# A change to a kernel

A Trainium2 kernel in raw Bass. Each change is traced through the code before it is run; then its result is given, and at the end why.

## The inputs

From the reference program:

~~~python
kernel_name = 'mk_macaron_d1_jaxref_r8_5e2197'
~~~

The reference program's inputs, by name, type and shape:

~~~text
L0_attn_x: float32 [2, 512, 256]
L0_attn_wq: float32 [2048, 256]
L0_attn_wk: float32 [512, 256]
L0_attn_wv: float32 [512, 256]
L0_attn_wo: float32 [256, 2048]
L0_ffn_gate_w: float32 [32, 256]
L0_ffn_Wg: float32 [32, 256, 96]
L0_ffn_Wu: float32 [32, 256, 96]
L0_ffn_Wd: float32 [32, 96, 256]
L0_ffn_cWg: float32 [16, 256, 128]
L0_ffn_cWu: float32 [16, 256, 128]
L0_ffn_cWd: float32 [16, 128, 256]
~~~

## The kernel

This version passes the check below. Parts that the changes do not touch are left out, as marked.

~~~python
import numpy as np
import concourse.bass as bass
from concourse import mybir
from contextlib import ExitStack
P = 128
B, S, D = 2, 512, 256
T = B * S
TT = T // P
SB = S // P
KD = D // P
H, HKV, DH = 16, 4, 128
GROUPS = H // HKV
# ... lines 13 to 28 left out
QUAD_AT = [SEQ.index(E + q) for q in range(SLOT_TILES - E)]
XG, YB, ZB = 4, 4, 6
LAG = 8
HALF = S // 2
# ... lines 33 to 35 left out
def macaron_kernel(nc, x_in, gate, w_exp, w_ch, w_down, w_up_piece, w_down_piece, wq, wk, wv, wo, decay, key_decay, cos, sin, ident, tri, iotas, iota16, out):
# ... lines 37 to 42 left out
    with ctx:
        def sb(name, shape, dt=f32):
            return ctx.enter_context(nc.sbuf_tensor(name, shape, dt))
        def sem(name):
            return ctx.enter_context(nc.semaphore(name))
# ... lines 48 to 55 left out
        xn_sb = sb("xn_sb", [P, TT, D])
        shared = sb("shared", [P, 8 * S + KD * T])
        xnT = shared[:, 8 * S:].rearrange("p (k t) -> p k t", k=KD)
        ident_sb = sb("ident_sb", [P, P])
# ... lines 60 to 98 left out
        slot_r = sb("slot_r", [P, TOP_K, TT], f16)
        grains_up = sb("grains_up", [1, 1], i32)
        n_quads = sb("n_quads", [1, 1], i32)
        grain_ge = sb("grain_ge", [GRAINS, E])
        grain_e = sb("grain_e", [GRAINS, 1])
        grain_e_sb = sb("grain_e_sb", [1, GRAINS], i32)
        ids = sb("ids", [P, QW], i32)
        ids_sum = sb("ids_sum", [P, QW])
        dest_k = sb("dest_k", [P, QW])
        dest_empty = sb("dest_empty", [P, QW])
        dest = sb("dest", [P, QW], i32)
        rot = sb("rot", [P, 2, S])
        cos_sb, sin_sb = rot[:, 0, :], rot[:, 1, :]
        wkv_sb = sb("wkv_sb", [P, 2, KD, DH])
        wk_sb, wv_sb = wkv_sb[:, 0, :, :], wkv_sb[:, 1, :, :]
        wq_all = sb("wq_all", [P, 2, KD, DH])
        wq_sb = [wq_all[:, u, :, :] for u in range(2)]
        wo_all = sb("wo_all", [P, 2, D])
        wo_sb = [wo_all[:, u, :] for u in range(2)]
        decay_all = sb("decay_all", [P, 2, S])
        decay_sb = [decay_all[:, u, :] for u in range(2)]
        rope = shared[:, 4 * S:8 * S].rearrange("p (a s) -> p a s", s=S)
# ... lines 121 to 131 stand in the diff
        key_decay_sb = sb("key_decay_sb", [P, 2 * H])
        oT_all = sb("oT_all", [P, 2 * S])
        oT = [oT_all[:, u * S:(u + 1) * S] for u in range(2)]
        with nc.sbuf_tensor("w_exp_sb", [P, E * EXP_COLS], f32) as w_exp_sb:
# ... lines 136 to 145 stand in the diff
        room = room[:, 2 * KD * T:]
        oT_hi, oT_lo = [[room[:, (2 * a + u) * S:(2 * a + u + 1) * S] for u in range(2)] for a in range(2)]
        room = room[:, 4 * S:]
        w_whole = {("q", u): wq_all[:, u, :, :].rearrange("p k n -> p (k n)") for u in range(2)}
        w_whole |= {("o", u): wo_sb[u] for u in range(2)}
        w_whole |= {("k", 0): wkv_sb[:, 0, :, :].rearrange("p k n -> p (k n)")}
        w_hi, w_lo = [{key: room[:, (a + 5 * b) * D:(a + 5 * b + 1) * D] for a, key in enumerate(w_whole)} for b in range(2)]
        chosen = probs_all[:, 0:TT * TOP_K * E].rearrange("p (t k e) -> p t k e", t=TT, k=TOP_K)
        xg = [decay_all[:, u // 2, (u % 2) * D:(u % 2 + 1) * D] for u in range(XG)]
        xgT = [oT_all[:, u * D:(u + 1) * D].rearrange("p (k t) -> p k t", k=KD) for u in range(2)]
        silu_g = [rot[:, 0, u * WI:(u + 1) * WI] for u in range(2)]
        act = [rot[:, 1, u * WI:(u + 1) * WI] for u in range(2)]
        actT = [wkv_sb[:, u, :, :] for u in range(2)]
        y_sb = [probs_all[:, u * D:(u + 1) * D] for u in range(YB)]
        z_rooms = [kqT[:, 0:2, :].rearrange("p a s -> p (a s)"), kqT[:, 2:4, :].rearrange("p a s -> p (a s)"),
                   rope[:, 0:2, :].rearrange("p a s -> p (a s)"), rope[:, 2:4, :].rearrange("p a s -> p (a s)"),
                   oT_all[:, :], probs_all[:, 0:TOP_K * D]]
        z_sb = [room.rearrange("p (k d) -> p k d", d=D) for room in z_rooms]
        up_piece = [shared[:, j * UP_COLS:(j + 1) * UP_COLS] for j in range(4)]
        down_piece = [shared[:, 4 * UP_COLS + j * DOWN_COLS:4 * UP_COLS + (j + 1) * DOWN_COLS] for j in range(4)]
        hot_r = rope[:, :, :].rearrange("p a s -> p (a s)").bitcast(f16).rearrange("p (k r t) -> p k r t", r=P, t=TT)
        hot_q = v_all[:, :].bitcast(f16).rearrange("p (k q t) -> p k q t", q=QW, t=TT)
        slot_pick = oT_all[:, :].rearrange("p (t k e) -> p t k e", t=TT, k=TOP_K)
        dest_hot = kqT[:, 0, 0:TOP_K * QW].rearrange("p (k q) -> p k q", q=QW)
        bank = [ctx.enter_context(nc.psum_tensor(f"bank{i}", [P, 512], f32)) for i in range(8)]
        xT_ps = [bank[0], bank[1]]
        logit_ps = [bank[2 + i % 6] for i in range(TT)]
        rank_ps, ids_ps, grain_ps = bank[3], bank[5], bank[6]
        h_ps, aT_ps, y_ps = [bank[2], bank[3]], [bank[4], bank[5]], [bank[6], bank[7]]
        o_ps, sc_ps = bank[1], [bank[2], bank[3]]
        res_ps = [bank[4 + i // 2][:, (i % 2) * D:(i % 2 + 1) * D] for i in range(TT)]
# ... lines 177 to 181 left out
        xn_ready, xnT_mm, xnT_copied = sem("xn_ready"), sem("xnT_mm"), sem("xnT_copied")
# ... lines 183 to 190 left out
        w_split_hi, w_split, xnT_split, o_split = sem("w_split_hi"), sem("w_split"), sem("xnT_split"), sem("o_split")
# ... lines 192 to 205 left out
        kv_in, wq_in, wo_in, decay_in = sem("kv_in"), sems("wq_in", 2), sems("wo_in", 2), sems("decay_in", 2)
        kv_copied = sem("kv_copied")
        idle_ready = sem("idle_ready")
        proj_mm, rope_read, roped = sem("proj_mm"), sem("rope_read"), sem("roped")
        scores_mm, masked = sem("scores_mm"), sems("masked", 2)
        v_scaled, q_scaled = sem("v_scaled"), sem("q_scaled")
        pv_mm, o_copied, wo_mm = sem("pv_mm"), sem("o_copied"), sem("wo_mm")
# ... lines 213 to 216 left out
            return n % buffers, n // buffers
        def uses(l, t, s, buffers):
            return (l * SLOT_TILES + t - s + buffers - 1) // buffers
        def skip(eng, l, t, rings):
            for ring in rings:
                for s, signal in enumerate(ring):
                    eng.wait_ge(signal, uses(l, t, s, len(ring)))
                    left = uses(l + 1, 0, s, len(ring)) - uses(l, t, s, len(ring))
                    if left:
                        eng.sem_inc(signal, left)
        def quads_used(eng, l):
            eng.wait_ge(used_ready, l + 1)
            return eng.value_load(n_quads[0:1, 0:1], min_val=0, max_val=SLOT_TILES - E)
        def further_quads(eng, quads, alone, done, t=MIN_TILES):
            if t >= SLOT_TILES:
                done(SLOT_TILES)
                return
            end = min(t + GROUP, SLOT_TILES)
            with eng.If(quads <= t - E):
                done(t)
            with eng.Else():
# ... lines 238 to 261 stand in the diff
            return (kind, 0 if kind == "k" else n % 2)
        split_order = [key for n in range(-1, UNITS) for key in splits(n)]
        order = projections(-1, None)
        for n in range(UNITS):
# ... lines 266 to 272 stand in the diff
            for i in range(TT):
                n = l * TT + i
                if between and i == ZB:
                    between()
                if n >= ZB:
                    sp.wait_ge(x_done, n - ZB + 1)
                sp.dma_start(z_sb[n % ZB], z_dram[l][i * P * TOP_K:(i + 1) * P * TOP_K, :]
                             .rearrange("(p k) d -> p k d", k=TOP_K)).then_inc(z_in[n % ZB], 16)
        def piece_experts(engine, q):
            _, es = nc.values_load_multi_w_load_instructions(
                grain_e_sb[0:1, 4 * q:4 * q + 4], engines=(engine,), min_val=0, max_val=E - 1,
                skip_runtime_bounds_check_because="clamped to E - 1")
            return es
        def stage_up(eng, l, q, es, signal):
            if q >= 1:
                s, n = slot_of(l, QUAD_AT[q - 1])
                eng.wait_ge(h_mm[s], n + 1)
            for j in range(4):
                eng.dma_start(up_piece[j], w_up_piece[bass.ds(es[j], 1), :, :].rearrange("e p n -> p (e n)")).then_inc(signal, 16)
        def stage_down(eng, l, q, es, signal):
            if q >= 1:
# ... lines 294 to 301 left out
                es = piece_experts(mybir.EngineType.SP, q)
                stage_up(sp, l, q, es, up_staged[l])
                stage_down(sp, l, q, es, down_staged[l])
        @block.sync
        def _(sp):
            for i in range(TT):
                sp.dma_start(x_sb[:, i, :], x_in[i * P:(i + 1) * P, :]).then_inc(x_loaded[i], 16)
                if i == 1:
                    sp.dma_start(ident_sb[:], ident[:, :]).then_inc(gate_in, 16)
                    sp.dma_start(gate_sb[:], gate[:, :, :]).then_inc(gate_in, 16)
            sp.dma_start(tri_sb[:], tri[:, :, :]).then_inc(const_in, 16)
            sp.dma_start(iota16_sb[:], iota16[:, :, :]).then_inc(const_in, 16)
            sp.dma_start(iotas_sb[:], iotas[:, :]).then_inc(const_in, 16)
            sp.dma_start(key_decay_sb[:], key_decay[:, :]).then_inc(const_in, 16)
            def load_chunk(c):
                sp.dma_start(w_exp_sb[:, 2 * c * EXP_COLS:2 * (c + 1) * EXP_COLS].rearrange("p (e n) -> p e n", e=2), w_exp[2 * c:2 * c + 2, :, :].rearrange("e p n -> p e n")).then_inc(w_in[c], 16)
                sp.dma_start(w_ch_sb[:, c * CH_COLS:(c + 1) * CH_COLS], w_ch[c, :, :]).then_inc(w_in[c], 16)
                sp.dma_start(w_down_sb[:, c * 2 * D:(c + 1) * 2 * D].rearrange("p (e n) -> p e n", e=2), w_down[2 * c:2 * c + 2, :, :].rearrange("e p n -> p e n")).then_inc(w_in[c], 16)
            for c in range(NCH):
                if c >= NCH - BEHIND:
                    sp.wait_ge(xg_ready[0][max(0, c - (NCH - XG))], 16)
# ... lines 323 to 354 stand in the diff
                             w_exp[2 * c:2 * c + 2, :, :].rearrange("e p n -> p e n")).then_inc(w_reloaded, 16)
            stage_quads(sp, 1)
            load_results(sp, 1)
            for i in range(TT):
                sp.wait_ge(x_done, TT + i + 1)
                sp.dma_start(out[i * P:(i + 1) * P, :], x_sb[:, i, :]).then_inc(out_stored, 16)
            sp.wait_ge(out_stored, 16 * TT)
        def split_lo(pool, key):
            buffer = split_buffer(key)
            pool.wait_ge(w_split_hi, split_order.index(key) + 1)
            nc.gpsimd.tensor_tensor(w_lo[buffer], w_whole[buffer], w_hi[buffer].bitcast(f32),
                                    ALU.subtract).then_inc(w_split, 1)
        def moe_pool(pool, l):
            pool.wait_ge(xn_stored[l], 16 * TT)
            pool.wait_ge(ids_ready, l + 1)
            def gather(t):
                s, n = slot_of(l, t, XG)
                pool.wait_ge(xg_used[s], n)
                pool.indirect_dma_start(out=xg[s], out_offset=None, in_=xn_dram[l][:, :],
                                        in_offset=bass.IndirectOffsetOnAxis(ap=ids[:, SEQ[t]:SEQ[t] + 1], axis=0)
                                        ).then_inc(xg_ready[l][t % XG], 16)
# ... lines 376 to 398 left out
            tiles(0, MIN_TILES)
            quads = quads_used(pool, l)
            for t in range(MIN_TILES - LAG, MIN_TILES):
                scatter(t)
            further_quads(pool, quads, alone, done)
            lag = 0 if l else 5
            for i in range(TT + lag):
                n = l * TT + i
                if i < TT:
                    pool.wait_ge(z_scaled, n + 1)
                    nc.gpsimd.tensor_tensor(x_sb[:, i, :], x_sb[:, i, :], z_sb[n % ZB][:, TOP_K - 1, :], ALU.add).then_inc(x_part, 1)
                if l == 0 and i == TT - 1:
                    for key in splits(-1):
                        split_lo(pool, key)
                if l == 0 and i >= lag:
                    pool.wait_ge(xnT_copied, TT + i - lag + 1)
                    cols = slice((i - lag) * P, (i - lag + 1) * P)
                    nc.gpsimd.tensor_tensor(xnT_lo[:, :, cols], xnT[:, :, cols], xnT_hi[:, :, cols].bitcast(f32),
                                            ALU.subtract).then_inc(xnT_split, 1)
        @block.gpsimd
        def _(pool):
# ... lines 420 to 443 stand in the diff
                        add_rotated(p)
                if n >= 0:
                    for key in splits(n):
                        split_lo(pool, key)
                    for p in projections(n, "behind"):
                        if p in rotated:
                            add_rotated(p)
            moe_pool(pool, 1)
        def split_hi(act_e, key):
            kind, n = key
            if kind == "k":
                act_e.wait_ge(kv_in, (n + 1) * 32)
            else:
                act_e.wait_ge({"q": wq_in, "o": wo_in}[kind][n % 2], (n // 2 + 1) * 16)
# ... lines 458 to 482 stand in the diff
            n = l * TT + i
            act_e.wait_ge(z_in[n % ZB], 16 * (n // ZB + 1))
            z = z_sb[n % ZB][:, TOP_K - 1, :]
            nc.scalar.activation(z, z, ACT.Copy, scale=wgt[:, i, TOP_K - 1:TOP_K]).then_inc(z_scaled, 1)
        def norm_act(act_e, s, beside=None):
            def transposed(i):
                n = s * TT + i
                if s != 1:
                    act_e.wait_ge(xn_ready, n + 1)
                    act_e.dma_start(xn_dram[s // 2][i * P:(i + 1) * P, :], xn_sb[:, i, :]).then_inc(xn_stored[s // 2], 16)
                act_e.wait_ge(xnT_mm, n + 1)
                rows = xT_ps[n % 2][:, 0:D].rearrange("p (k t) -> p k t", k=KD)
                ins = nc.scalar.activation(xnT[:, :, i * P:(i + 1) * P], rows, ACT.Copy)
                if s == 1:
                    ins = nc.scalar.activation(xnT_hi[:, :, i * P:(i + 1) * P], rows, ACT.Copy)
                ins.then_inc(xnT_copied, 1)
            if s >= 1:
                nc.scalar.activation(table_warm[:, s:s + 1], ones_e[:, s:s + 1], ACT.Sqrt)
            if s == 1:
                for i in range(3):
                    scale_results(act_e, 0, i)
            for i in range(TT):
# ... lines 505 to 514 left out
                if s == 1 and i == TT - 3:
                    for key in splits(-1):
                        split_hi(act_e, key)
            for i in range(TT - lag, TT):
                transposed(i)
        def moe_act(act_e, l, beside=None):
# ... lines 521 to 528 left out
            def results_out(t):
                s, n = slot_of(l, t)
                act_e.wait_ge(y_mm[s], n + 1)
                y, _ = slot_of(l, t, YB)
                if t >= YB:
                    act_e.wait_ge(y_scattered[l][t % YB], t // YB * 16)
                nc.scalar.activation(y_sb[y], y_ps[s][:, 0:D], ACT.Copy).then_inc(y_copied, 1)
            def tiles(a, b):
                for t in range(a, b):
                    silu(t)
                    if t >= 2:
                        results_out(t - 2)
            def alone(t):
                silu(t)
                results_out(t)
            def done(t):
                skip(act_e, l, t, [silu_ready, [y_copied]])
            tiles(0, MIN_TILES)
            quads = quads_used(act_e, l)
            results_out(MIN_TILES - 2)
            results_out(MIN_TILES - 1)
            further_quads(act_e, quads, alone, done)
        @block.scalar
# ... lines 552 to 563 stand in the diff
                    scale_values(act_e, n + 1)
                for key in splits(n):
                    split_hi(act_e, key)
                for p in projections(n, "behind"):
                    if p in copied:
                        copy_projected(act_e, p)
                if n == UNITS - 1:
                    for i in range(SB):
                        residual_out(i)
                act_e.wait_ge(pv_mm, n + 1)
                if n >= 2:
                    act_e.wait_ge(wo_mm, n - 1)
                nc.scalar.activation(oT_hi[n % 2], o_ps[:, :], ACT.Copy).then_inc(o_copied, 1)
            def last_residuals():
                for i in range(SB, TT):
                    residual_out(i)
            moe_act(act_e, 1, last_residuals)
            for i in range(TT):
                scale_results(act_e, 1, i)
        def norm_dve(dve, tick, s, beside=None):
            done = {}
            def after(key):
                if key in done:
                    dve.wait_ge(dve_step, done[key])
# ... lines 588 to 628 left out
        def normalise(dve, s, i):
# ... lines 630 to 635 left out
            nc.vector.tensor_scalar(xn_sb[:, i, :], x_sb[:, i, :], mv[:, i, 0:1], rstd[:, i:i + 1],
                                    ALU.subtract, ALU.mult).then_inc(xn_ready, 1)
        def route_dve(dve, tick, link, l):
# ... lines 639 to 667 left out
            link(nc.vector.tensor_tensor_scan(grains_incl[:], ones_e[:], grains[:], 0.0, ALU.mult, ALU.add))
# ... lines 669 to 671 left out
            link(nc.vector.tensor_scalar(moved[:], grains_excl[:], float(GRAIN), float((E - 1) * P), ALU.mult, ALU.add))
            link(nc.vector.scalar_tensor_tensor(slot_moved[:], rank, float(P), moved[:].unsqueeze(1).broadcast_to([P, TT, E]),
                                                ALU.is_ge, ALU.mult))
            link(nc.vector.tensor_tensor(slot_te[:], rank, slot_moved[:], ALU.add))
            link(nc.vector.tensor_tensor(slot_pick, chosen, slot_te[:].unsqueeze(2).broadcast_to([P, TT, TOP_K, E]),
                                         ALU.mult))
# ... lines 678 to 684 left out
            for k in range(TOP_K):
# ... lines 686 to 690 left out
                nc.vector.tensor_tensor(hot_q[:, k, :, :], hot_q[:, k, :, :], tok16[:].unsqueeze(1).broadcast_to([P, QW, TT]),
                                        ALU.mult).then_inc(hot_q_ready, 1)
# ... lines 693 to 700 left out
            link(nc.vector.scalar_tensor_tensor(dest_hot, ids4, 0.0, iota_k.unsqueeze(2).broadcast_to([P, TOP_K, QW]),
                                                ALU.is_gt, ALU.mult))
            nc.vector.scalar_tensor_tensor(dest_empty[:], ids_sum[:], 0.0, dump, ALU.is_equal, ALU.mult)
            link(nc.vector.tensor_reduce(dest_k[:], dest_hot.rearrange("p k q -> p q k"), AX.X, ALU.add))
            link(nc.vector.scalar_tensor_tensor(dest_k[:], ids_sum[:], float(TOP_K), dest_k[:], ALU.mult, ALU.add))
# ... lines 706 to 709 left out
            link(nc.vector.scalar_tensor_tensor(wgt[:], top_exp[:], 0.5, top_sum[:].unsqueeze(2).broadcast_to([P, TT, TOP_K]),
                                                ALU.mult, ALU.mult))
# ... lines 712 to 716 left out
        def experts_dve(dve, l):
# ... lines 718 to 729 left out
            def product(t):
# ... lines 731 to 733 left out
                nc.vector.tensor_tensor(act[s][:, 0:MI], silu_g[s][:, 0:MI], h_ps[s][:, WI:WI + MI], ALU.mult)
                nc.vector.scalar_tensor_tensor(act[s][:, MI:WI], silu_g[s][:, MI:WI], SMALL_SCALE,
                                               h_ps[s][:, WI + MI:2 * WI], ALU.mult, ALU.mult).then_inc(act_ready[s], 1)
# ... lines 737 to 752 left out
            product(MIN_TILES - 1)
            hidden_in(MIN_TILES - 1)
            further_quads(dve, quads, alone, done)
        def combine(dve, l, i, k):
            n = l * TT + i
            if k == 0:
                dve.wait_ge(x_part, n + 1)
            return nc.vector.scalar_tensor_tensor(x_sb[:, i, :], z_sb[n % ZB][:, k, :], wgt[:, i, k:k + 1], x_sb[:, i, :],
                                                  ALU.mult, ALU.add)
        def attention_dve(dve):
            dve.wait_ge(const_in, 16 * (N_CONST + 2))
            def rotate(p):
                if p not in rotated:
                    return
                r = rotated.index(p)
                dve.wait_ge(proj_mm, order.index(p) + 1)
                if r >= 2:
                    dve.wait_ge(roped, r - 1)
                h = DH // 2
                ps = proj_bank[order.index(p)]
                nc.vector.tensor_tensor(rope_a[r % 2], ps[:, :], cos_sb, ALU.mult)
# ... lines 774 to 786 stand in the diff
            def split_output(n):
                dve.wait_ge(o_copied, n + 1)
# ... lines 789 to 797 stand in the diff
                mask(n, 0)
                for p in projections(n, "scores"):
                    rotate(p)
                mask(n, 1)
                for p in projections(n, "behind"):
                    rotate(p)
            return lambda: split_output(UNITS - 1)
        @block.vector
        def _(dve):
            chain = [0]
            def tick(ins):
                chain[0] += 1
                ins.then_inc(dve_step, 1)
                return chain[0]
            def link(ins):
                dve.wait_ge(dve_step, tick(ins))
            nc.vector.memset(idle_ones[:], 1.0).then_inc(idle_ready, 1)
            link(nc.vector.memset(ones_e[:], 1.0))
            norm_dve(dve, tick, 0)
            route_dve(dve, tick, link, 0)
            experts_dve(dve, 0)
# ... lines 819 to 834 left out
        def keep_busy(count):
            for _ in range(count):
                nc.tensor.matmul(bank[7][:, 0:P], idle_ones[:], idle_ones[:], start=True, stop=True)
        def transpose_rows(pe, s, after=None):
            for i in range(TT):
                n = s * TT + i
                pe.wait_ge(xn_ready, n + 1)
                if n >= 2:
                    pe.wait_ge(xnT_copied, n - 1)
                for k in range(KD):
                    ins = nc.tensor.transpose(xT_ps[n % 2][:, k * P:(k + 1) * P], xn_sb[:, i, k * P:(k + 1) * P], ident_sb[:])
# ... lines 846 to 850 left out
        def moe_pe(pe, l):
            def logits(i):
                pe.wait_ge(xnT_copied, 2 * l * TT + i + 1)
# ... lines 854 to 878 left out
            nc.tensor.transpose(grain_ps[0:1, 0:GRAINS], grain_e[:, 0:1], ident_sb[0:GRAINS, 0:GRAINS]).then_inc(grain_e_mm, 1)
# ... lines 880 to 882 left out
            def rows_T(t):
# ... lines 884 to 887 left out
                for k in range(KD):
                    ins = nc.tensor.transpose(xT_ps[s][:, k * P:(k + 1) * P], xg[g][:, k * P:(k + 1) * P], ident_sb[:])
# ... lines 890 to 898 left out
            def staged(t, early, late):
                if SEQ[t] >= MIN_TILES:
                    pe.wait_ge(late[l], 64 * (SEQ[t] - MIN_TILES + 1))
                elif SEQ[t] >= E:
# ... lines 903 to 920 left out
            def act_T(t):
# ... lines 922 to 924 left out
                nc.tensor.transpose(aT_ps[s][0:MI, 0:P], act[s][:, 0:MI], ident_sb[:])
                nc.tensor.transpose(aT_ps[s][:, P:2 * P], act[s][:, MI:WI], ident_sb[:]).then_inc(actT_mm[s], 1)
# ... lines 927 to 942 left out
                    if t >= 3:
                        down(t - 3)
                    if l == 0 and SEQ[t] < E and SEQ[t] % 2 == 0:
                        pe.wait_ge(w_in[SEQ[t] // 2], 48)
                    if l == 1 and t == 0:
                        pe.wait_ge(w_reloaded, 16 * NCH)
                    up(t)
            def alone(t):
                rows_T(t)
                up(t)
                act_T(t)
                down(t)
            def done(t):
                skip(pe, l, t, [xg_used, h_mm, actT_mm, y_mm])
            tiles(0, MIN_TILES)
            quads = quads_used(pe, l)
            act_T(MIN_TILES - 2)
            down(MIN_TILES - 3)
            act_T(MIN_TILES - 1)
            down(MIN_TILES - 2)
            down(MIN_TILES - 1)
# ... lines 964 to 988 stand in the diff
                        for k in range(KD):
                            i = b * SB + t
# ... lines 991 to 1028 stand in the diff
                        pe.wait_ge(q_scaled, n + 1)
# ... lines 1030 to 1049 stand in the diff
                i = 2 * pair
                pe.wait_ge(x_done, i + 2)
                nc.tensor.matmul(bank[4 + pair][:, :], ident_sb[:], x_sb[:, i:i + 2, :], start=True, stop=False, skip_group_check=True)
            def beside(i):
                if i == 2:
                    residual(0)
                if i == 4:
                    residual(1)
                if i == 7:
                    for p in projections(-1, None):
                        project(p)
            transpose_rows(pe, 1, beside)
            for n in range(UNITS):
                scores(n, 0)
                for p in projections(n, "scores"):
                    project(p)
# ... lines 1066 to 1072 stand in the diff
                for p in projections(n, "behind"):
                    project(p)
                products(n)
            output(UNITS - 1)
        @block.tensor
        def _(pe):
            pe.wait_ge(idle_ready, 1)
            keep_busy(16)
            pe.wait_ge(gate_in, 32)
            moe_pe(pe, 0)
            attention_pe(pe)
            moe_pe(pe, 1)
def _constants():
    f = np.float32
    half = np.arange(0, DH, 2, dtype=f) / f(DH)
    inv_freq = (f(1.0) / np.power(f(10000.0), half)).astype(f)
    ang = np.arange(S, dtype=f)[:, None] * inv_freq[None, :]
    c, s = np.cos(ang).astype(f).T, np.sin(ang).astype(f).T
    cos = np.concatenate([c, c], 0)
    sin = np.concatenate([s, -s], 0)
    lam = np.exp2(-8.0 * np.arange(1, H + 1, dtype=f) / f(H)).astype(f)
    diff = np.arange(HALF, dtype=f)[None, :] - np.arange(P, dtype=f)[:, None]
    within = np.where(diff[None] >= 0, np.exp(-lam[:, None, None] * np.maximum(diff, 0)[None]), 0.0)
    to_query = np.exp(-lam[:, None, None] * np.arange(1, HALF + 1, dtype=f)[None, None, :]) * np.ones((H, P, 1))
    decay = np.concatenate([within, to_query], 2).astype(f)
    key = (np.arange(P)[:, None, None] + P * np.arange(2)[None, None, :]).astype(f)
    key_decay = np.exp(-lam[None, :, None] * (HALF - 1 - key)).astype(f).reshape(P, 2 * H)
# ... lines 1100 to 1106 left out
    return dict(decay=decay, key_decay=key_decay, cos=cos, sin=sin, ident=ident, tri=tri, iotas=iotas, iota16=iota16)
def kernel(L0_attn_x, L0_attn_wq, L0_attn_wk, L0_attn_wv, L0_attn_wo, L0_ffn_gate_w, L0_ffn_Wg, L0_ffn_Wu, L0_ffn_Wd,
# ... lines 1109 to 1119 left out
    arrays = dict(
# ... lines 1121 to 1126 left out
        wq=contract_first(L0_attn_wq, H), wk=contract_first(L0_attn_wk, HKV), wv=contract_first(L0_attn_wv, HKV),
        wo=np.asarray(L0_attn_wo).reshape(D, H, DH).transpose(1, 2, 0),
# ... lines 1129 to 1131 left out
    for name, a in arrays.items():
        arrays[name] = a = np.ascontiguousarray(a)
        args[name] = nc.dram_tensor(name, a.shape, _mybir.dt.from_np(a.dtype), kind="ExternalInput").ap()
    args["out"] = nc.dram_tensor("out", (T, D), _mybir.dt.float32, kind="ExternalOutput").ap()
    macaron_kernel(nc, **args)
    r = _run(nc, [arrays], core_ids=[0])
    return r.results[0]["out"].reshape(B, S, D)
~~~

## The check

Each version is built for the chip and then run in the instruction-level simulator with its race detector on. The run must end, and the outputs must be finite and agree with the reference within bounds. A version can fail by a data race, a semaphore race, a deadlock, NaN or inf, wrong values, a read of memory that it has not written, or a refusal by the build. The simulator fills memory that was never written with NaN and refuses most reads of bytes that still belong to an earlier tile.

## Change 1, to the kernel above

~~~diff
--- before.py
+++ after.py
@@ -121,11 +121,9 @@
         rope_a, rope_b = [rope[:, u, :] for u in range(2)], [rope[:, 2 + u, :] for u in range(2)]
         kqT = shared[:, 0:4 * S].rearrange("p (a s) -> p a s", s=S)
         v_all = sb("v_all", [P, TT * DH])
-        xn_flat = xn_sb[:, :, :].rearrange("p t d -> p (t d)")
-        kT = [[kqT[:, b, :] for b in range(B)], [xn_flat[:, b * S:(b + 1) * S] for b in range(B)]]
+        kT = [kqT[:, u, :] for u in range(2)]
         qT = [kqT[:, 2 + u, :] for u in range(2)]
-        v_sb = [v_all[:, :].rearrange("p (t d) -> p t d", t=TT),
-                xn_flat[:, B * S:2 * B * S].rearrange("p (t d) -> p t d", t=TT)]
+        v_sb = [v_all[:, u * S:(u + 1) * S].rearrange("p (t d) -> p t d", t=SB) for u in range(2)]
         probs_all = sb("probs_all", [P, TOP_K * D])
         PAIR = HALF + P
         probs = [probs_all[:, c * PAIR:(c + 1) * PAIR] for c in range(2)]
@@ -136,10 +134,9 @@
             pass
         split_sb = sb("split_sb", [P, 2 * KD * T + 4 * S + 10 * D], f32r)
         state_sb = sb("state_sb", [P, E * EXP_COLS - (2 * KD * T + 4 * S + 10 * D)])
-        k_tok = [[state_sb[:, (2 * a + b) * HALF:(2 * a + b + 1) * HALF].rearrange("p (t d) -> p t d", d=DH) for b in range(B)]
-                 for a in range(2)]
-        v_dec, q_dec = [[state_sb[:, (4 + 2 * a + u) * HALF:(5 + 2 * a + u) * HALF] for u in range(2)] for a in range(2)]
-        state = [state_sb[:, 8 * HALF + u * DH:8 * HALF + (u + 1) * DH] for u in range(2)]
+        k_tok = [state_sb[:, u * HALF:(u + 1) * HALF].rearrange("p (t d) -> p t d", d=DH) for u in range(2)]
+        v_dec, q_dec = [[state_sb[:, (2 + 2 * a + u) * HALF:(3 + 2 * a + u) * HALF] for u in range(2)] for a in range(2)]
+        state = [state_sb[:, 6 * HALF + u * DH:6 * HALF + (u + 1) * DH] for u in range(2)]
         room = split_sb[:, :]
         xnT_hi = room[:, 0:KD * T].rearrange("p (k t) -> p k t", k=KD)
         xnT_lo = room[:, KD * T:2 * KD * T].rearrange("p (k t) -> p k t", k=KD)
@@ -238,24 +235,22 @@
                 for u in range(t, end):
                     alone(u)
                 further_quads(eng, quads, alone, done, end)
-        UNITS, GU = H * B, GROUPS * B
+        UNITS, GS = H * B, HKV * B
         def projections(n, place):
-            g, m = n // GU, n % GU
+            G, m = n // GROUPS, n % GROUPS
             if n < 0:
-                return [("q", 0, 0), ("k", 0, 0), ("v", 0, 0), ("v", 0, 1), ("k", 0, 1), ("t", 0, 0)]
+                return [("q", 0), ("k", 0), ("v", 0), ("t", 0)]
             if place == "scores":
-                return [("q", n + 1, (n + 1) % B)] if n + 1 < UNITS else []
-            if g + 1 < HKV and m >= 2:
-                return [("vvkktt"[m - 2], g + 1, m % 2)]
-            return [("t", 0, 1)] if n == 0 else []
+                return [("q", n + 1)] if n + 1 < UNITS else []
+            return [("vkt"[m - 1], G + 1)] if m >= 1 and G + 1 < GS else []
         def splits(n):
             if n < 0:
-                return [("q", 0), ("k", 0)]
-            found = [("o", n // 2)] if n % 2 == 0 else [("q", (n + 3) // 2)] if n + 3 < UNITS else []
-            if n == 0:
-                found.append(("q", 1))
-            if n % GU == 3 and n // GU + 1 < HKV:
-                found.append(("k", n // GU + 1))
+                return [("q", 0), ("k", 0), ("q", 1)]
+            found = [("o", n)]
+            if n + 2 < UNITS:
+                found.append(("q", n + 2))
+            if n % GROUPS == 1 and n // GROUPS + 1 < GS:
+                found.append(("k", n // GROUPS + 1))
             return found
         def split_buffer(key):
             kind, n = key
@@ -266,7 +261,7 @@
             order += projections(n, "scores") + projections(n, "behind")
         rotated = [p for p in order if p[0] in "qk"]
         copied = [p for p in order if p[0] in "vt"]
-        proj_bank = [bank[a] for a in (2, 3, 6, 0, 1)] + [bank[0]] * (len(order) - 5)
+        proj_bank = [bank[a] for a in (2, 3, 0, 1)] + [bank[0]] * (len(order) - 4)
         block = ctx.enter_context(nc.Block())
         def load_results(sp, l, between=None):
             sp.wait_ge(results_stored, l + 1)
@@ -323,32 +318,45 @@
                     sp.wait_ge(w_in[c - DEPTH], 48)
                 load_chunk(c)
             stage_quads(sp, 0)
-            def load_kv(g):
-                if g >= 1:
-                    sp.wait_ge(proj_mm, max(order.index((kind, g - 1, 1)) for kind in "kv") + 1)
-                sp.dma_start(wk_sb, wk[g, :, :]).then_inc(kv_in, 16)
-                sp.dma_start(wv_sb, wv[g, :, :]).then_inc(kv_in, 16)
-            def load_head(h):
-                u = h % 2
-                if h >= 2:
-                    sp.wait_ge(proj_mm, order.index(("q", 2 * (h - 2) + 1, 1)) + 1)
-                sp.dma_start(wq_sb[u], wq[h, :, :]).then_inc(wq_in[u], 16)
-                if h >= 2:
-                    sp.wait_ge(pv_mm, B * (h - 1))
-                sp.dma_start(decay_sb[u], decay[h, :, :]).then_inc(decay_in[u], 16)
-                if h >= 2:
-                    sp.wait_ge(wo_mm, 2 * (h - 1))
-                sp.dma_start(wo_sb[u], wo[h, :, :]).then_inc(wo_in[u], 16)
+            def load_kv(G):
+                if G >= 1:
+                    sp.wait_ge(proj_mm, max(order.index((kind, G - 1)) for kind in "kv") + 1)
+                sp.dma_start(wk_sb, wk[G % HKV, :, :]).then_inc(kv_in, 16)
+                sp.dma_start(wv_sb, wv[G % HKV, :, :]).then_inc(kv_in, 16)
+            def load_q(n):
+                if n >= 2:
+                    sp.wait_ge(proj_mm, order.index(("q", n - 2)) + 1)
+                sp.dma_start(wq_sb[n % 2], wq[n % H, :, :]).then_inc(wq_in[n % 2], 16)
+            def load_decay(n):
+                if n >= 2:
+                    sp.wait_ge(masked[1], n - 1)
+                    sp.wait_ge(q_scaled, n - 1)
+                sp.dma_start(decay_sb[n % 2], decay[n % H, :, :]).then_inc(decay_in[n % 2], 16)
+            def load_o(n):
+                if n >= 2:
+                    sp.wait_ge(wo_mm, n - 1)
+                sp.dma_start(wo_sb[n % 2], wo[n % H, :, :]).then_inc(wo_in[n % 2], 16)
             def first_loads():
                 load_kv(0)
-                load_head(0)
+                load_q(0)
+                load_q(1)
+                load_decay(0)
                 sp.dma_start(cos_sb, cos[:, :]).then_inc(const_in, 16)
                 sp.dma_start(sin_sb, sin[:, :]).then_inc(const_in, 16)
             load_results(sp, 0, first_loads)
-            for h in range(1, H):
-                load_head(h)
-                if h % GROUPS == 1 and h // GROUPS + 1 < HKV:
-                    load_kv(h // GROUPS + 1)
+            load_o(0)
+            load_decay(1)
+            load_q(2)
+            load_kv(1)
+            for n in range(UNITS):
+                if n + 3 < UNITS:
+                    load_q(n + 3)
+                if n + 1 < UNITS:
+                    load_o(n + 1)
+                if n + 2 < UNITS:
+                    load_decay(n + 2)
+                if n % GROUPS == 3 and n // GROUPS + 2 < GS:
+                    load_kv(n // GROUPS + 2)
             sp.wait_ge(wo_mm, UNITS)
             for c in range(NCH):
                 sp.dma_start(w_exp_sb[:, 2 * c * EXP_COLS:2 * (c + 1) * EXP_COLS].rearrange("p (e n) -> p e n", e=2),
@@ -420,24 +428,23 @@
             moe_pool(pool, 0)
             def add_rotated(p):
                 r = rotated.index(p)
-                kind, n, b = p
+                kind, n = p
                 pool.wait_ge(rope_read, r + 1)
                 if kind == "k":
                     if n >= 2:
-                        pool.wait_ge(scores_mm, (n - 1) * GU * 2)
-                    dst = kT[n % 2][b]
+                        pool.wait_ge(scores_mm, (n - 1) * GROUPS * 2)
+                    dst = kT[n % 2]
                 else:
                     if n >= 2:
                         pool.wait_ge(scores_mm, (n - 1) * 2)
                     dst = qT[n % 2]
                 nc.gpsimd.tensor_tensor(dst, rope_a[r % 2], rope_b[r % 2], ALU.add).then_inc(roped, 1)
                 if kind == "q":
-                    h = n // B
                     pool.wait_ge(roped, r + 1)
-                    pool.wait_ge(decay_in[h % 2], (h // 2 + 1) * 16)
+                    pool.wait_ge(decay_in[n % 2], (n // 2 + 1) * 16)
                     if n >= 2:
                         pool.wait_ge(pv_mm, n - 1)
-                    nc.gpsimd.tensor_tensor(q_dec[n % 2], dst[:, HALF:], decay_sb[h % 2][:, HALF:], ALU.mult).then_inc(q_scaled, 1)
+                    nc.gpsimd.tensor_tensor(q_dec[n % 2], dst[:, HALF:], decay_sb[n % 2][:, HALF:], ALU.mult).then_inc(q_scaled, 1)
             for n in range(-1, UNITS):
                 for p in projections(n, "scores"):
                     if p in rotated:
@@ -458,25 +465,25 @@
             buffer = split_buffer(key)
             nc.scalar.activation(w_hi[buffer], w_whole[buffer], ACT.Copy).then_inc(w_split_hi, 1)
         def copy_projected(act_e, p):
-            kind, g, b = p
+            kind, G = p
             act_e.wait_ge(proj_mm, order.index(p) + 1)
             src = proj_bank[order.index(p)]
             if kind == "v":
-                if g >= 2:
-                    act_e.wait_ge(pv_mm, (g - 1) * GU)
-                dst, src = v_sb[g % 2][:, b * SB:(b + 1) * SB, :], src[:, :]
+                if G >= 2:
+                    act_e.wait_ge(pv_mm, (G - 1) * GROUPS)
+                dst, src = v_sb[G % 2], src[:, :]
             else:
-                if g >= 2:
-                    act_e.wait_ge(scores_mm, (g - 1) * GU * 2)
-                dst, src = k_tok[g % 2][b], src[:, 0:HALF]
+                if G >= 2:
+                    act_e.wait_ge(scores_mm, (G - 1) * GROUPS * 2)
+                dst, src = k_tok[G % 2], src[:, 0:HALF]
             nc.scalar.activation(dst, src.rearrange("p (t d) -> p t d", d=DH), ACT.Copy).then_inc(kv_copied, 1)
         def scale_values(act_e, n):
-            g, h, b = n // GU, n // B, n % B
-            act_e.wait_ge(kv_copied, copied.index(("v", g, b)) + 1)
+            G, h = n // GROUPS, n % H
+            act_e.wait_ge(kv_copied, copied.index(("v", G)) + 1)
             if n >= 2:
                 act_e.wait_ge(scores_mm, 2 * (n - 2) + 1)
             for t in range(2):
-                ins = nc.scalar.activation(v_dec[n % 2][:, t * DH:(t + 1) * DH], v_sb[g % 2][:, b * SB + t, :], ACT.Copy,
+                ins = nc.scalar.activation(v_dec[n % 2][:, t * DH:(t + 1) * DH], v_sb[G % 2][:, t, :], ACT.Copy,
                                            scale=key_decay_sb[:, 2 * h + t:2 * h + t + 1])
             ins.then_inc(v_scaled, 1)
         def scale_results(act_e, l, i):
@@ -552,12 +559,11 @@
         def _(act_e):
             moe_act(act_e, 0)
             norm_act(act_e, 1)
-            copy_projected(act_e, ("v", 0, 0))
+            copy_projected(act_e, ("v", 0))
             scale_values(act_e, 0)
-            copy_projected(act_e, ("v", 0, 1))
-            copy_projected(act_e, ("t", 0, 0))
+            copy_projected(act_e, ("t", 0))
             def residual_out(i):
-                act_e.wait_ge(wo_mm, UNITS - 1 if i < SB else UNITS)
+                act_e.wait_ge(wo_mm, H if i < SB else UNITS)
                 nc.scalar.activation(x_sb[:, i, :], res_ps[i], ACT.Copy).then_inc(x2_copied, 1)
             for n in range(UNITS):
                 if n + 1 < UNITS:
@@ -774,13 +780,12 @@
                 nc.vector.tensor_tensor(rope_b[r % 2][0:h, :], ps[h:DH, :], sin_sb[h:DH, :], ALU.mult)
                 nc.vector.tensor_tensor(rope_b[r % 2][h:DH, :], ps[0:h, :], sin_sb[0:h, :], ALU.mult).then_inc(rope_read, 1)
             def mask(n, c):
-                h = n // B
                 if c == 0:
                     dve.wait_ge(pv_mm, n)
-                    dve.wait_ge(decay_in[h % 2], (h // 2 + 1) * 16)
+                    dve.wait_ge(decay_in[n % 2], (n // 2 + 1) * 16)
                 dve.wait_ge(scores_mm, 2 * n + c + 1)
                 for a, b in ((0, HALF), (HALF, PAIR)):
-                    ins = nc.vector.tensor_tensor(probs[c][:, a:b], sc_ps[c][:, a:b], decay_sb[h % 2][:, 0:b - a], ALU.mult)
+                    ins = nc.vector.tensor_tensor(probs[c][:, a:b], sc_ps[c][:, a:b], decay_sb[n % 2][:, 0:b - a], ALU.mult)
                 if c == 0:
                     ins = nc.vector.tensor_copy(state[n % 2], sc_ps[0][:, PAIR:PAIR + DH])
                 ins.then_inc(masked[c], 1)
@@ -789,9 +794,8 @@
                 if n >= 2:
                     dve.wait_ge(wo_mm, n - 1)
                 nc.vector.tensor_tensor(oT_lo[n % 2], o_ps[:, :], oT_hi[n % 2].bitcast(f32), ALU.subtract).then_inc(o_split, 1)
-            rotate(("q", 0, 0))
-            rotate(("k", 0, 0))
-            rotate(("k", 0, 1))
+            rotate(("q", 0))
+            rotate(("k", 0))
             for n in range(UNITS):
                 if n >= 1:
                     split_output(n - 1)
@@ -964,25 +968,22 @@
             further_quads(pe, quads, alone, done)
         def attention_pe(pe):
             def project(p):
-                kind, n, b = p
+                kind, n = p
+                b = n // H if kind == "q" else n // HKV
                 at = order.index(p)
-                if at == 5:
-                    pe.wait_ge(kv_copied, 2)
+                if at == 4:
+                    pe.wait_ge(kv_copied, copied.index(("v", 0)) + 1)
                 elif at >= 5 and order[at - 1] in copied:
                     pe.wait_ge(kv_copied, copied.index(order[at - 1]) + 1)
                 elif at >= 5:
                     pe.wait_ge(rope_read, rotated.index(order[at - 1]) + 1)
-                else:
+                if kind != "t":
                     pe.wait_ge(xnT_copied, TT + (b + 1) * SB)
-                if kind == "q":
-                    key = ("q", n // B)
-                elif kind == "k":
-                    key = ("k", n)
                 if kind == "t":
-                    pe.wait_ge(roped, rotated.index(("k", n, b)) + 1)
+                    pe.wait_ge(roped, rotated.index(("k", n)) + 1)
                     for t in range(2):
                         cols = slice(t * P, (t + 1) * P)
-                        ins = nc.tensor.transpose(proj_bank[at][:, cols], kT[n % 2][b][:, cols], ident_sb[:])
+                        ins = nc.tensor.transpose(proj_bank[at][:, cols], kT[n % 2][:, cols], ident_sb[:])
                 elif kind == "v":
                     pe.wait_ge(kv_in, (n + 1) * 32)
                     for t in range(SB):
@@ -991,38 +992,35 @@
                             ins = nc.tensor.matmul(proj_bank[at][:, t * DH:(t + 1) * DH], xnT[:, k, i * P:(i + 1) * P], wv_sb[:, k, :],
                                                    start=(k == 0), stop=(k == KD - 1))
                 else:
-                    pe.wait_ge(w_split, split_order.index(key) + 1)
+                    pe.wait_ge(w_split, split_order.index(p) + 1)
                     pe.wait_ge(xnT_split, (b + 1) * SB)
                     hi, lo = [w.rearrange("p (k n) -> p k n", k=KD)
-                              for w in (w_hi[split_buffer(key)], w_lo[split_buffer(key)])]
+                              for w in (w_hi[split_buffer(p)], w_lo[split_buffer(p)])]
                     for k in range(KD):
                         for w, x in ((hi, xnT_hi), (lo, xnT_hi), (hi, xnT_lo)):
                             ins = nc.tensor.matmul(proj_bank[at][:, :], w[:, k, :], x[:, k, b * S:(b + 1) * S],
                                                    start=(k == 0 and w is hi and x is xnT_hi), stop=(k == KD - 1 and x is xnT_lo))
                 ins.then_inc(proj_mm, 1)
             def scores(n, c):
-                g, b = n // GU, n % B
+                G = n // GROUPS
                 if c == 0:
-                    pe.wait_ge(roped, max(rotated.index(("q", n, b)), rotated.index(("k", g, b))) + 1)
+                    pe.wait_ge(roped, max(rotated.index(("q", n)), rotated.index(("k", G))) + 1)
                 pe.wait_ge(masked[c], n)
                 for t in range(2):
                     j = 2 * c + t
-                    ins = nc.tensor.matmul(sc_ps[c][:, t * HALF:t * HALF + HALF - t * P], kT[g % 2][b][:, j * P:(j + 1) * P],
+                    ins = nc.tensor.matmul(sc_ps[c][:, t * HALF:t * HALF + HALF - t * P], kT[G % 2][:, j * P:(j + 1) * P],
                                            qT[n % 2][:, j * P:(c + 1) * HALF], start=True, stop=True)
                 if c == 0:
-                    pe.wait_ge(kv_copied, copied.index(("t", g, b)) + 1)
+                    pe.wait_ge(kv_copied, copied.index(("t", G)) + 1)
                     pe.wait_ge(v_scaled, n + 1)
                     for t in range(2):
-                        ins = nc.tensor.matmul(sc_ps[0][:, PAIR:PAIR + DH], k_tok[g % 2][b][:, t, :], v_dec[n % 2][:, t * DH:(t + 1) * DH],
+                        ins = nc.tensor.matmul(sc_ps[0][:, PAIR:PAIR + DH], k_tok[G % 2][:, t, :], v_dec[n % 2][:, t * DH:(t + 1) * DH],
                                                start=(t == 0), stop=(t == 1))
                 ins.then_inc(scores_mm, 1)
             def products(n):
-                g, b = n // GU, n % B
+                G = n // GROUPS
                 pe.wait_ge(o_split, n)
-                if n == 0:
-                    pe.wait_ge(rope_read, rotated.index(("k", 0, 1)) + 1)
-                if n % GU < B:
-                    pe.wait_ge(kv_copied, copied.index(("v", g, b)) + 1)
+                pe.wait_ge(kv_copied, copied.index(("v", G)) + 1)
                 for c in range(2):
                     pe.wait_ge(masked[c], n + 1)
                     if c == 1:
@@ -1030,20 +1028,19 @@
                         nc.tensor.matmul(o_ps[:, HALF:], state[n % 2], q_dec[n % 2], start=True, stop=False, skip_group_check=True)
                     for t in range(2):
                         j = 2 * c + t
-                        ins = nc.tensor.matmul(o_ps[:, j * P:(c + 1) * HALF], v_sb[g % 2][:, b * SB + j, :],
+                        ins = nc.tensor.matmul(o_ps[:, j * P:(c + 1) * HALF], v_sb[G % 2][:, j, :],
                                                probs[c][:, t * HALF:t * HALF + HALF - t * P],
                                                start=(j == 0), stop=(t == 1), skip_group_check=True)
                 ins.then_inc(pv_mm, 1)
             def output(n):
-                h = n // B
-                key = ("o", h)
+                key = ("o", n)
                 pe.wait_ge(w_split, split_order.index(key) + 1)
                 pe.wait_ge(o_split, n + 1)
                 hi, lo = w_hi[split_buffer(key)], w_lo[split_buffer(key)]
                 for t in range(SB):
                     cols = slice(t * P, (t + 1) * P)
                     for o, w in ((oT_hi, hi), (oT_lo, hi), (oT_hi, lo)):
-                        ins = nc.tensor.matmul(res_ps[(n % B) * SB + t], o[n % 2][:, cols], w, start=False, stop=False,
+                        ins = nc.tensor.matmul(res_ps[(n // H) * SB + t], o[n % 2][:, cols], w, start=False, stop=False,
                                                skip_group_check=True)
                 ins.then_inc(wo_mm, 1)
             def residual(pair):
@@ -1066,7 +1063,6 @@
                 scores(n, 1)
                 if n == 0:
                     residual(3)
-                    pe.wait_ge(kv_copied, 1)
                     residual(2)
                 if n >= 1:
                     output(n - 1)
~~~

### Trace

1. Hunks in order.
 - kT and v_sb become two slots each, and the `xn_sb` aliases go.
 - `state_sb` is repacked: k_tok at 0 to 2 HALF, v_dec and q_dec at 2 to 6 HALF, state from 6 HALF.
 - Units become batch-outer: `UNITS` = 32 and `GS` = 8, with new `projections` and `splits`.
 - `proj_bank` becomes banks 2, 3, 0, 1, then 0.
 - SP gets `load_kv`, one per group, and `load_q`, `load_decay` and `load_o`, one per unit.
 - Pool, ACT and DVE index by n and G. Residuals 0 to 3 wait for `wo_mm` 16.
 - PE: `project`, `scores`, `products` and `output` are re-indexed, and two waits go.

2. Do the orders agree? For n = -1: q0, k0, v0, t0. Unit 0 adds q1; unit 1 adds q2, v1; unit 2 adds q3, k1; unit 3 adds q4, t1. The last group, units 28 to 31, adds only q29, q30 and q31. Rotated begins q0, k0, q1, q2, q3, k1; copied begins v0, t0, v1, t1. ACT's head copies v0, scales 0, copies t0, which matches `copied`. DVE's head rotates q0, k0, which matches `rotated`.

3. Batch and head indices. q uses `b = n // H`, so q16 takes batch 1 and `wq[0]`. v and k use `b = n // HKV`, so G = 4 takes batch 1 and `wk[0]`. `scale_values` uses `h = n % H`. Output 16 goes to `res_ps[4..7]`. All agree with the reordered units, so the values stand.

4. Weight slots. `load_q(n)` waits for q(n-2)'s `proj_mm`; that projection waited for `w_split`, hence for both readers of the raw weights. ACT's `split_hi` waits for the load, so w_hi and w_lo are free as well. `load_o(n)` waits for `wo_mm` n-1, so output n-2 is complete. `load_kv(G)` waits for both k and v of G-1. Three in-order loads per ring never let one count stand for another: a slot's next load follows the use of the last. `kv_in` is shared by two DMAs, but both are needed at (n+1)*32, and the next pair is issued only after the projections that needed the full count.

5. Decay slots. `load_decay(2)` waits for `masked[1]` 1 and `q_scaled` 1. Mask(0,1) follows mask(0,0) on DVE, whose queue is FIFO, and Pool's reader is covered by the second wait. The middle case, `load_decay(17)`, waits for 16 and 16, which is units 0 to 15. This closes.

6. Could SP's new order deadlock? At iteration n it wants q(n+1) projected, output n-1 done and unit n masked, all PE/DVE unit n. PE unit n wants q(n+1) loaded at iteration n-2, o(n-1) at n-2 and decay n at n-2. ACT unit n splits o(n) and q(n+2), both loaded at iteration n-1. k1 is split at unit 1 and loaded before the loop. k2 is split at unit 5 and loaded at iteration 3, which wants k1 projected at unit 2. The last, k7, is loaded at iteration 23 and split at unit 25. For splits(-1), q1 is loaded in `first_loads`, before SP's `x_done` wait at i = 6. No cycle appears.

7. K, V and token slots. `add_rotated(("k", 2))` waits for `scores_mm` 8, all of group 0, and runs at unit 6. v2 is copied at unit 5 after `pv_mm` 4. t2 is copied at unit 7 after `scores_mm` 8. v_dec for n waits for `2*(n-2)+1`, the increment on the state matmul of scores(n-2,0). q_dec for n waits for `pv_mm` n-1. `scale_values(4)` at ACT unit 3 needs v1, copied at unit 1. Each reader is counted.

8. Projection bank 0. q1 at index 4 waits for v0's copy. q2 at 5 waits for q1's `rope_read`; v1 at 6 waits for q2's; q3 at 7 waits for v1's copy. The predecessor's read always closes the bank.

9. Banks 1, 2 and 3 at unit 0. scores(0,0) waits for `roped` 2, so DVE has read banks 2 and 3. It then waits for `kv_copied` 2, so t0 has left bank 1 before products(0). The removed wait for k(0,1) guarded a projection that is gone. Bank 6 no longer holds v, so dropping `kv_copied` 1 before `residual(2)` exposes nothing.

10. Banks 0 and 1 against the norm transposes. t0 in bank 1 waits for `roped` 2; Pool adds only after `moe_pool(0)`, which waited for `xnT_copied` TT+8. Bank 1 closes. v0 in bank 0 waits only for `xnT_copied` TT+4. Tile 6 was transposed into bank 0 and ACT reads it for count TT+7. PE's tile 7 waits for n-1 = 14, which is TT+6, one short. q0 and k0 wait for `xnT_split` 4, which Pool gives after TT+4, and for `w_split` 2, given after ACT's splits at i = 5. Neither names tile 6's copy.

11. Is there another path? PE also waits for `xn_ready` 16 before the tile 7 transposes. Tile 7's normalisation needs `rstd`, and the printed `table_warm` Sqrt suggests that ACT makes it in the loop whose lines 505 to 514 are left out. If that Sqrt stands behind ACT's copy of tile 6, ACT's FIFO orders the bank 0 read before v0. If it stands ahead, only tile 7's transposes and the twelve q0 and k0 matmuls separate them. The printed lines do not decide the lag. This stays open.

12. Residuals. Outputs 0 to 15 fill banks 4 and 5, 16 to 31 fill banks 6 and 7. ACT reads tiles 0 to 3 after `wo_mm` 16, at unit 31, while PE writes other banks. Tiles 4 to 7 wait for 32. Residual starts clear each bank once, and outputs use start=False on columns already written. This closes.

13. Space and early reads. `state_sb` use falls to 6*256 + 256 columns. The names are all defined: G, `GS`, and `split_order.index(p)` with p = ("q", n) or ("k", n) matching the split keys. `wo_sb[0]` is loaded by `load_o(0)` before the split at unit 0.

14. Weighing. Loads, slots, counts and indices close throughout. The riskiest new access is v0 in bank 0 beside ACT's last read there, whose closing line would lie in the omitted norm code. The rest of the reordering is complete, so the forecast leans to a pass, with a PSUM race as the main alternative.

Verdict before the run: it passes the check (chance of passing: 66 in 100).

### Result

The version failed with a data race.

~~~text
PsumBankConflict: PSUM bank conflict (core 0): PE WRITE(bank0) and the earlier Activation READ(bank0) both use PSUM bank 0, partitions 0-31, and nothing orders them: the earlier instruction is Activation instruction #131 and engine PE is only synchronized with Activation instructions through #129.
Prior Instruction I-5371 : ACT Activation out=[dt.float32r@split_sb_set+768:[[8704, 128], [1024, 2], [1, 128]]] in=[dt.float32@bank0_set:[[512, 128], [1, 256]], 0, 1, 0] func=ActivationFunctionType.Copy  update:S[xnT_copied]++1
Current Instruction I-11056 :  PE Matmult wait:S[kv_in]>=32 out=[dt.float32@bank0_set:[[512, 128], [1, 128]]] in=[dt.float32@wkv_sb_set+256:[[512, 128], [1, 128]], dt.float32@shared_set+4096:[[6144, 128], [1, 128]]] start_tensor_calc=True stop_tensor_calc=False tile_size=(128, 128) tile_position=(0, 0) 
~~~

## Trying a fix

Step 10 names this fault. PE I-11056 is v0's first matmul into bank 0; ACT I-5371, output offset 768, is tile 6's `xnT_hi` copy. v0's wait reaches `TT + SB`, 12; that copy supplies 15. A wait for `2 * TT` also covers bank 1 before t0.

~~~diff
--- before.py
+++ after.py
@@ -972,5 +972,7 @@
                 b = n // H if kind == "q" else n // HKV
                 at = order.index(p)
-                if at == 4:
+                if at == 2:
+                    pe.wait_ge(xnT_copied, 2 * TT)
+                elif at == 4:
                     pe.wait_ge(kv_copied, copied.index(("v", 0)) + 1)
                 elif at >= 5 and order[at - 1] in copied:
~~~

Index 2 is v0, so the new wait puts both of ACT's last transpose reads, banks 0 and 1, before v0 and t0. The unpatched kernel waited for the same count in the same projection list, for v(0, 1), so tile 7's transposes must already be issued and no deadlock should arise. No space or later count changes. The remaining risk is a second fault in the reordered units, though their slots and counts close on a recount. Chance of passing: 88 in 100.

The patched version passed the check.

The run confirms that v0's wait for `2 * TT` closes the reported pair and that nothing else fails the check; the patched version was not run on a chip. The patch cures the fault. The kernel that waited for 16 for `("v", 0, 1)` is the one before change 1; the version with change 1 has no such projection. That tile 7's transposes are issued before this wait rests on the left-out lines 846 to 850, and the run ended without a deadlock. Count 15 would cover bank 0, so the patch also orders v0 after tile 7's copy, which bank 0 does not need. Its cover of bank 1 was already there through `roped` 2. Keeping v0 in bank 6 was another place to mend.

## Why change 1 failed

By the Trainium skill's PSUM page, different engines need ordering per bank and quadrant. Before the change, batch 0's v stood in bank 6, and the first projections in banks 0 and 1 had b = 1, so they waited for every tile's copy.

A chip is exposed too: v0 overwrites columns that ACT may still be reading, and the page says hardware neither stalls nor arbitrates. Whether the two overlap in time was not run.

The trace in hindsight. Step 10 found the exact pair. Step 11 then let a possible order through tile 7's `rstd` hold the question open, and step 14 leaned to a pass on it. No printed wait supplied that order, and the message shows that no such path covered tile 6's copy.

The printed code gave a sign. In the passing kernel `proj_bank` began with banks 2, 3, 6, 0, 1: bank 0 went to `("v", 0, 1)` and bank 1 to `("k", 0, 1)`. Both have b = 1, so their wait was TT + 8 = 16. The reorder passed bank 0 to a batch 0 projection and its count fell to 12. Step 10 did not make that comparison.

Step 10's closing of bank 1 for t0, and step 9's finding on the dropped `kv_copied` wait, hold by the printed code. The patched version passed without that wait.

To carry over. When a change gives a PSUM bank to a different user, recompute that user's waits against the last access, read or write, by another engine to that bank and quadrant, here 12, or 14 with PE's earlier wait, against 15. A count that falls short, with no printed wait that covers it, should weigh as a race.
